# A change to a kernel

A Trainium2 kernel in raw Bass. Each change is traced through the code before it is run; then its result is given, and at the end why.

## The inputs

From the reference program:

~~~python
kernel_name = 'mk_dlrm_tower_d1_rec_r8_031a1e'
~~~

The reference program's inputs, by name, type and shape:

~~~text
dense_ctx: float32 [1024, 16]
ids: int32 [1024, 16]
tbl_0: float32 [1000, 256]
tbl_1: float32 [1250, 256]
tbl_2: float32 [1250, 256]
tbl_3: float32 [1000, 256]
tbl_4: float32 [1000, 256]
tbl_5: float32 [1000, 256]
tbl_6: float32 [1250, 256]
tbl_7: float32 [12500, 256]
tbl_8: float32 [1000, 256]
tbl_9: float32 [1250, 256]
tbl_10: float32 [12500, 256]
tbl_11: float32 [1250, 256]
tbl_12: float32 [12500, 256]
tbl_13: float32 [12500, 256]
tbl_14: float32 [12500, 256]
tbl_15: float32 [12500, 256]
W_top1: float32 [64, 512]
b_top1: float32 [512]
W_top2: float32 [512, 256]
b_top2: float32 [256]
W_top3: float32 [256, 1]
L0_rec_Ws: float32 [3, 16, 256]
L0_rec_bs: float32 [3, 16]
~~~

## The kernel

This version passes the check below.

~~~python
from contextlib import ExitStack
import concourse.bass as bass
from concourse import mybir
ALU = mybir.AluOpType
ACT = mybir.ActivationFunctionType
F32 = mybir.dt.float32
I32 = mybir.dt.int32
AX_X = mybir.AxisListType.X
P = 128
B = 1024
F = 16
E = 256
HALVES = E // P
FE = HALVES * P
TILES = B // P
STEPS = F // 2
LAYERS = 3
CTX = 16
H_IN = LAYERS * F + CTX
H1 = 512
H2 = 256
MAIN = [4 * j for j in range(STEPS)]
RING = sum(MAIN[:STEPS - 1])
SLOT = [sum(MAIN[:j]) if j < STEPS - 1 else MAIN[1] + MAIN[2] for j in range(STEPS)]
GROUP = 4
GROUP_SLOT = [SLOT[j] + GROUP * i for j in range(STEPS) for i in range(MAIN[j] // GROUP)]
ROUNDS = len(GROUP_SLOT) // 4
ROUND_STEP = [min(j for j in range(STEPS) if sum(MAIN[:j + 1]) >= 4 * GROUP * (r + 1)) for r in range(ROUNDS)]
DIAG_ROUND = ROUNDS - 2
ODD_ROUND = ROUNDS + 1
N_ROUND = ROUNDS + 2
BANKS = 5
BANK_OF_PRODUCTS = [(0, 0), (0, 1), (1, 0), (1, 1), (2, 0), (2, 1), (3, 1)]
BANK_ROUND = [1, 3, 6, 7, ODD_ROUND]
BANK_COLS = [GROUP * P] * 4 + [2 * P]
SUM_SLOTS = sum(BANK_COLS) // P
POOL_G_FIRST = [0] * STEPS
POOL_G = [0, 0, 1, 1, 2, 2, 2, 2]
POOL_G_LAST = [0, 1, 2, 3, 3, 4, 4, 4]
GATHERED_AT = [[], [], [0], [1, 2], [3], [4], [], [5, 6, 7]]
N_DVE = STEPS
N_POOL = sum(g > 0 for g in POOL_G)
XBANKS = 4
ACC_OF_BANK = [0, 1, 1, 0, 1]
ACC_OF_PT = 0
SETUP_STEPS = 10
SHARED = 6
def pool_features(t):
    if isinstance(t, int) and t in (0, TILES - 1):
        return POOL_G_LAST if t else POOL_G_FIRST
    return POOL_G
def pool_count(t, j):
    if isinstance(t, int) and t == 0:
        return 0
    return N_POOL * (t - 1) + sum(g > 0 for g in pool_features(t)[:j + 1])
def place(r):
    return r if r < DIAG_ROUND else r + 1
def last_round(slots):
    groups = [i for i, s in enumerate(GROUP_SLOT) if s in slots]
    return place(max(i for i in groups if i < (sum(MAIN[:STEPS - 1]) // GROUP)) // 4)
def last_round_any(slots):
    return place(max(i for i, s in enumerate(GROUP_SLOT) if s in slots) // 4)
def build(nc, dense_ctx, ids, tables, W_top1, b_top1, W_top2, b_top2, W_top3, Ws, bs, out):
    with ExitStack() as ctx:
        def sb(name, shape, dt=F32):
            return ctx.enter_context(nc.sbuf_tensor(name, shape, dt))
        def ps(name, shape, dt=F32):
            return ctx.enter_context(nc.psum_tensor(name, shape, dt))
        def sem(name):
            return ctx.enter_context(nc.semaphore(name))
        idx = sb("idx", [P, 2, F], I32)
        rows = sb("rows", [P, F, E])
        xt = sb("xt", [P, 2, F, FE])
        prod = sb("prod", [P, RING, FE])
        diag = sb("diag", [P, F, FE])
        odd = sb("odd", [P, STEPS, FE])
        relu0 = sb("relu0", [P, SUM_SLOTS, P])
        pt = sb("pt", [P, GROUP * P])
        y = sb("y", [P, 2, F // 4, F // 2, 4 * F])
        h = sb("h", [P, 2, P])
        ident = sb("ident", [P, P])
        fold = sb("fold", [P, 2 * F])
        z0_part = sb("z0_part", [P, P])
        second = sb("second", [P, 1])
        w_rows = sb("w_rows", [LAYERS * F, E])
        w0 = sb("w0", [P, HALVES, 2, 2 * F])
        w0_half = sb("w0_half", [P, HALVES, 2 * F])
        w12 = sb("w12", [P, HALVES, 2 * F])
        bias_all = sb("bias_all", [P, LAYERS * F])
        bias_masked = sb("bias_masked", [P, F])
        bias0 = sb("bias0", [P, 1])
        bias0_2nd = sb("bias0_2nd", [P, 1])
        bias_bank = sb("bias_bank", [P, 3])
        vec_rows = sb("vec_rows", [8, P])
        vec = sb("vec", [P, 8])
        w1 = sb("w1", [H_IN, H1])
        w2 = sb("w2", [P, H1 // P, H2])
        h_t = sb("h_t", [H_IN, P])
        hid1 = sb("hid1", [P, H1 // P, P])
        hid2 = sb("hid2", [P, H2 // P, P])
        score = sb("score", [1, B])
        x_ps = [ps(f"x_ps{i}", [P, 2, FE]) for i in range(XBANKS)]
        acc = [ps(f"acc{i}", [P, GROUP * P]) for i in range(2)]
        p_ps = ps("p_ps", [P, F // 4, 2, F, 4])
        mlp = ps("mlp", [P, H1])
        idx_loaded = [sem(f"idx_loaded{i}") for i in range(2)]
        ctx_loaded = [sem(f"ctx_loaded{i}") for i in range(2)]
        weights_loaded = sem("weights_loaded")
        rows_landed = [sem(f"rows_landed{j}") for j in range(STEPS)]
        zeroed = sem("zeroed")
        ident_ready = sem("ident_ready")
        setup_turned = sem("setup_turned")
        setup_copied = sem("setup_copied")
        setup_step = sem("setup_step")
        turned = sem("turned")
        copied = sem("copied")
        squared = sem("squared")
        dve_mult = sem("dve_mult")
        pool_mult = sem("pool_mult")
        odd_mult = sem("odd_mult")
        rounds_done = sem("rounds_done")
        projected = sem("projected")
        relued = sem("relued")
        pt_copied = sem("pt_copied")
        z0_summed = sem("z0_summed")
        z0_copied = sem("z0_copied")
        z0_folded = sem("z0_folded")
        z0_ready = sem("z0_ready")
        p_ready = sem("p_ready")
        y_ready = sem("y_ready")
        y_summed = sem("y_summed")
        y_shared = sem("y_shared")
        h_turned = sem("h_turned")
        h_copied = sem("h_copied")
        hid1_ready = sem("hid1_ready")
        hid1_relued = sem("hid1_relued")
        hid2_ready = sem("hid2_ready")
        hid2_relued = sem("hid2_relued")
        zero_ready = sem("zero_ready")
        score_ready = sem("score_ready")
        score_copied = sem("score_copied")
        out_written = sem("out_written")
        ids_t = ids.rearrange("(t p) f -> t p f", p=P)
        ctx_t = dense_ctx.rearrange("(t p) c -> t p c", p=P)
        def need(eng, semaphore, value):
            if not isinstance(value, int) or value > 0:
                eng.wait_ge(semaphore, value)
        def over_tiles(eng, tile):
            for t in range(3):
                tile(t, t % 2)
            with eng.Fori(0, (TILES - 4) // 2) as pair:
                tile(2 * pair + 3, 1)
                tile(2 * pair + 4, 0)
            tile(TILES - 1, (TILES - 1) % 2)
        def loads(t, parity):
            return 8 * (t - parity) + 16
        def free_slots(eng, t, j):
            slots = range(SLOT[j], SLOT[j] + MAIN[j])
            if j == STEPS - 1:
                eng.wait_ge(rounds_done, N_ROUND * t + last_round(slots) + 1)
            elif not is_first(t):
                eng.wait_ge(rounds_done, N_ROUND * (t - 1) + last_round_any(slots) + 1)
        def is_first(t):
            return isinstance(t, int) and t == 0
        def is_last(t):
            return isinstance(t, int) and t == TILES - 1
        def exists(t):
            return not isinstance(t, int) or 0 <= t < TILES
        def mlp_bank(t):
            return acc[1] if is_last(t) else mlp
        block = ctx.enter_context(nc.Block())
        @block.sync
        def _(sp):
            sp.dma_start(idx[:, 0, :], ids_t[0]).then_inc(idx_loaded[0], 16)
            sp.dma_start(idx[:, 1, :], ids_t[1]).then_inc(idx_loaded[1], 16)
            sp.dma_start(w_rows[:, :], Ws.rearrange("l o e -> (l o) e")).then_inc(weights_loaded, 16)
            sp.dma_start(vec_rows[0:4, :], b_top1.rearrange("(c p) -> c p", p=P)).then_inc(weights_loaded, 16)
            sp.dma_start(vec_rows[4:6, :], b_top2.rearrange("(c p) -> c p", p=P)).then_inc(weights_loaded, 16)
            sp.dma_start(vec_rows[6:8, :], W_top3.rearrange("(c p) o -> c (p o)", p=P)).then_inc(weights_loaded, 16)
            sp.dma_start(bias_all[:, :], bs.rearrange("l o -> (l o)").partition_broadcast(P)).then_inc(weights_loaded, 16)
            sp.dma_start(w1[:, :], W_top1).then_inc(weights_loaded, 16)
            sp.dma_start(w2[:, :, :], W_top2.rearrange("(c p) n -> p c n", p=P)).then_inc(weights_loaded, 16)
            sp.dma_start(h[:, 0, LAYERS * F:H_IN], ctx_t[0]).then_inc(ctx_loaded[0], 16)
            sp.dma_start(h[:, 1, LAYERS * F:H_IN], ctx_t[1]).then_inc(ctx_loaded[1], 16)
            def load_idx(t, parity):
                sp.wait_ge(turned, STEPS * (t - 1))
                sp.dma_start(idx[:, parity, :], ids_t[t]).then_inc(idx_loaded[parity], 16)
            def load_ctx(t, parity):
                sp.wait_ge(h_turned, t - 1)
                sp.dma_start(h[:, parity, LAYERS * F:H_IN], ctx_t[t]).then_inc(ctx_loaded[parity], 16)
            load_idx(2, 0)
            load_idx(3, 1)
            with sp.Fori(0, TILES // 2 - 2) as pair:
                for parity in range(2):
                    load_idx(2 * pair + 4 + parity, parity)
                    load_ctx(2 * pair + 2 + parity, parity)
            load_ctx(TILES - 2, 0)
            load_ctx(TILES - 1, 1)
            sp.wait_ge(score_copied, TILES)
            sp.dma_start(out.rearrange("b o -> o b"), score[:, :]).then_inc(out_written, 16)
            sp.wait_ge(out_written, 16)
        @block.gpsimd
        def _(pool):
            pool.memset(ident[:, :], 0.0).then_inc(zeroed, 1)
            pool.wait_ge(zeroed, 1)
            pool.affine_select(out=ident[:, :], in_=ident[:, :], compare_op=ALU.not_equal, fill=1.0,
                               base=0, pattern=[[-1, P]], channel_multiplier=1).then_inc(ident_ready, 1)
            def gather(parity, j):
                for f in (2 * j, 2 * j + 1):
                    pool.indirect_dma_start(
                        out=rows[:, f, :], out_offset=None, in_=tables[f],
                        in_offset=bass.IndirectOffsetOnAxis(ap=idx[:, parity, f:f + 1], axis=0),
                    ).then_inc(rows_landed[j], 16)
            def multiply(t, parity, j):
                pool.wait_ge(copied, STEPS * t + j + 1)
                free_slots(pool, t, j)
                n = pool_features(t)[j]
                new_x = xt[:, parity, 2 * j:2 * j + 2, :]
                old_x = xt[:, parity, 0:n, :]
                out_ = prod[:, SLOT[j]:SLOT[j] + MAIN[j], :].rearrange("p (f g) e -> p f g e", f=2)[:, :, 0:n, :]
                if n == 1:
                    pool.tensor_tensor(out_[:, :, 0, :], old_x.to_broadcast([P, 2, FE]), new_x,
                                       ALU.mult).then_inc(pool_mult, 1)
                else:
                    pool.tensor_tensor(out_, old_x.unsqueeze(1).to_broadcast([P, 2, n, FE]),
                                       new_x.unsqueeze(2).to_broadcast([P, 2, n, FE]),
                                       ALU.mult).then_inc(pool_mult, 1)
            def multiply_odd(t, parity):
                pool.wait_ge(copied, STEPS * t + STEPS)
                need(pool, rounds_done, N_ROUND * t)
                by_pair = xt[:, parity, :, :].rearrange("p (j two) e -> p j two e", two=2)
                pool.tensor_tensor(odd[:, :, :], by_pair[:, :, 0, :], by_pair[:, :, 1, :],
                                   ALU.mult).then_inc(odd_mult, 1)
            def tile(t, parity):
                for j in range(STEPS):
                    if j == 2 and exists(t + 1):
                        pool.wait_ge(idx_loaded[1 - parity], loads(t + 1, 1 - parity))
                    if pool_features(t)[j]:
                        multiply(t, parity, j)
                    if j == STEPS - 1 and not is_first(t):
                        multiply_odd(t, parity)
                    if exists(t + 1):
                        for g in GATHERED_AT[j]:
                            if is_first(t):
                                pool.wait_ge(turned, g + 1)
                            gather(1 - parity, g)
                if is_first(t):
                    multiply_odd(t, parity)
            pool.wait_ge(idx_loaded[0], 16)
            for j in range(STEPS):
                gather(0, j)
            over_tiles(pool, tile)
        @block.scalar
        def _(act):
            act.wait_ge(setup_step, 2)
            act.wait_ge(setup_turned, 1)
            for half in range(HALVES):
                turned_w = mlp[:, half * 64:half * 64 + LAYERS * F]
                act.copy(w0[:, half, 0, 0:F], turned_w[:, 0:F])
                act.copy(w0[:, half, 1, F:2 * F], turned_w[:, 0:F])
                act.mul(w0_half[:, half, 0:F], turned_w[:, 0:F], 0.5)
                act.copy(w12[:, half, :], turned_w[:, F:3 * F])
            act.copy(vec[:, :], mlp[:, P:P + 8]).then_inc(setup_copied, 1)
            def features(t, parity, j):
                act.wait_ge(turned, STEPS * t + j + 1)
                if j == 0 and exists(t - 2):
                    act.wait_ge(projected, t - 1)
                    act.wait_ge(odd_mult, t - 1)
                act.copy(xt[:, parity, 2 * j:2 * j + 2, :], x_ps[j % XBANKS][:, :, :]).then_inc(copied, 1)
            def squares(t, parity, q):
                if q == 0:
                    need(act, rounds_done, N_ROUND * (t - 1) + DIAG_ROUND + 1 if exists(t - 1) else 0)
                act.wait_ge(copied, STEPS * t + 2 * q + 2)
                act.activation(diag[:, 4 * q:4 * q + 4, :], xt[:, parity, 4 * q:4 * q + 4, :],
                               ACT.Square).then_inc(squared, 1)
            def relu_bank(t, k):
                act.wait_ge(rounds_done, N_ROUND * t + BANK_ROUND[k] + 1)
                if k == 0 and exists(t - 1):
                    act.wait_ge(z0_summed, t)
                n = BANK_COLS[k] // P
                act.activation(relu0[:, GROUP * k:GROUP * k + n, :].rearrange("p n b -> p (n b)"),
                               acc[ACC_OF_BANK[k]][:, 0:BANK_COLS[k]], ACT.Relu,
                               bias=bias_bank[:, max(k - 2, 0):max(k - 2, 0) + 1], scale=2.0).then_inc(relued, 1)
            def copy_pt(t):
                act.wait_ge(projected, t + 1)
                need(act, p_ready, t)
                act.copy(pt[:, :], acc[ACC_OF_PT][:, :]).then_inc(pt_copied, 1)
            def copy_z0_part(t):
                act.wait_ge(z0_summed, t + 1)
                act.copy(z0_part[:, :], mlp[:, 0:P]).then_inc(z0_copied, 1)
            def copy_z0(t, parity):
                act.wait_ge(z0_folded, t + 1)
                act.wait_ge(ctx_loaded[parity], loads(t, parity))
                act.copy(h[:, parity, 0:F], mlp[:, 0:F]).then_inc(z0_ready, 1)
            def sum_layer(t, parity, layer, half, outputs=F // 2):
                act.wait_ge(y_ready, 4 * t + 2 * (layer - 1) + half + 1)
                for i in range(outputs):
                    o = layer * F + half * (F // 2) + i
                    last = act.activation(y[:, half, :, i, :], y[:, half, :, i, :], ACT.Relu,
                                          bias=bias_all[:, o:o + 1], accum_out=h[:, parity, o:o + 1])
                last.then_inc(y_summed, 1)
            def copy_h(t):
                act.wait_ge(h_turned, t + 1)
                act.copy(h_t[:, :], mlp_bank(t)[0:H_IN, 0:P]).then_inc(h_copied, 1)
            def relu_hid1(t):
                act.wait_ge(hid1_ready, t + 1)
                for c in range(H1 // P):
                    last = act.activation(hid1[:, c, :], mlp_bank(t)[:, c * P:(c + 1) * P], ACT.Relu, bias=vec[:, c:c + 1])
                last.then_inc(hid1_relued, 1)
            def relu_hid2(t):
                act.wait_ge(hid2_ready, t + 1)
                for c in range(H2 // P):
                    last = act.activation(hid2[:, c, :], mlp_bank(t)[:, c * P:(c + 1) * P], ACT.Relu, bias=vec[:, 4 + c:5 + c])
                last.then_inc(hid2_relued, 1)
            def copy_score(t):
                act.wait_ge(score_ready, t + 1)
                act.copy(score[:, bass.ts(t, P)], mlp_bank(t)[0:1, 0:P]).then_inc(score_copied, 1)
            def tile(t, parity):
                one, two, three = exists(t - 1), exists(t - 2), exists(t - 3)
                other = 1 - parity
                features(t, parity, 3)
                features(t, parity, 4)
                if three:
                    copy_h(t - 3)
                if one:
                    relu_bank(t - 1, 2)
                if two:
                    sum_layer(t - 2, parity, 1, 1)
                features(t, parity, 5)
                if three:
                    relu_hid1(t - 3)
                if one:
                    relu_bank(t - 1, 3)
                features(t, parity, 6)
                if one:
                    relu_bank(t - 1, 4)
                features(t, parity, 7)
                if three:
                    relu_hid2(t - 3)
                squares(t, parity, 0)
                if three:
                    copy_score(t - 3)
                if two:
                    sum_layer(t - 2, parity, 2, 0)
                if exists(t + 1):
                    features(t + 1, other, 0)
                squares(t, parity, 1)
                if one:
                    copy_z0_part(t - 1)
                if two:
                    sum_layer(t - 2, parity, 2, 1)
                if exists(t + 1):
                    features(t + 1, other, 1)
                relu_bank(t, 0)
                squares(t, parity, 2)
                if exists(t + 1):
                    features(t + 1, other, 2)
                if one:
                    copy_z0(t - 1, other)
                squares(t, parity, 3)
                relu_bank(t, 1)
                if is_last(t):
                    copy_h(t - 2)
                copy_pt(t)
                if one:
                    sum_layer(t - 1, other, 1, 0)
            def finish(t, parity):
                other = 1 - parity
                relu_hid1(t - 2)
                sum_layer(t - 1, other, 1, 1)
                relu_hid2(t - 2)
                relu_bank(t, 2)
                copy_score(t - 2)
                relu_bank(t, 3)
                relu_bank(t, 4)
                sum_layer(t - 1, other, 2, 0)
                sum_layer(t - 1, other, 2, 1, F // 2 - SHARED)
                copy_h(t - 1)
                sum_layer(t, parity, 1, 0)
                sum_layer(t, parity, 1, 1, F // 2 - SHARED)
                relu_hid1(t - 1)
                sum_layer(t, parity, 2, 0)
                relu_hid2(t - 1)
                sum_layer(t, parity, 2, 1, F // 2 - SHARED)
                copy_score(t - 1)
                copy_h(t)
                relu_hid1(t)
                relu_hid2(t)
                copy_score(t)
            for j in range(3):
                features(0, 0, j)
            act.wait_ge(setup_step, SETUP_STEPS)
            over_tiles(act, tile)
            finish(TILES - 1, (TILES - 1) % 2)
        @block.vector
        def _(dve):
            dve.memset(w0[:, :, :, :], 0.0).then_inc(setup_step, 1)
            dve.memset(w0_half[:, :, :], 0.0).then_inc(setup_step, 1)
            dve.memset(h[:, :, H_IN:P], 0.0)
            dve.memset(fold[:, F:2 * F], 0.0)
            steps = [2]
            def link(instruction):
                instruction.then_inc(setup_step, 1)
                steps[0] += 1
                dve.wait_ge(setup_step, steps[0])
            dve.wait_ge(ident_ready, 1)
            dve.wait_ge(weights_loaded, 16 * 7)
            link(dve.tensor_reduce(fold[:, 0:F], ident[:, :].rearrange("p (k o) -> p o k", o=F), AX_X, ALU.add))
            link(dve.tensor_reduce(second[:, :], ident[:, :].rearrange("p (k o) -> p k o", o=2 * F)[:, :, F:2 * F],
                                   mybir.AxisListType.XY, ALU.add))
            link(dve.tensor_tensor(bias_masked[:, :], fold[:, 0:F], bias_all[:, 0:F], ALU.mult))
            link(dve.tensor_reduce(bias0[:, :], bias_masked[:, :], AX_X, ALU.add))
            link(dve.tensor_tensor(bias0_2nd[:, :], bias0[:, :], second[:, :], ALU.mult))
            link(dve.tensor_scalar(bias_bank[:, 0:1], bias0[:, :], 2.0, None, ALU.mult))
            link(dve.tensor_tensor(bias_bank[:, 1:2], bias0[:, :], bias0_2nd[:, :], ALU.add))
            link(dve.scalar_tensor_tensor(out=bias_bank[:, 2:3], in0=bias0_2nd[:, :], scalar=-2.0,
                                          in1=bias_bank[:, 0:1], op0=ALU.mult, op1=ALU.add))
            assert steps[0] == SETUP_STEPS
            def multiply(t, parity, j):
                dve.wait_ge(copied, STEPS * t + j + 1)
                free_slots(dve, t, j)
                g0, g1 = pool_features(t)[j], 2 * j
                n = g1 - g0
                out_ = prod[:, SLOT[j]:SLOT[j] + MAIN[j], :].rearrange("p (f g) e -> p f g e", f=2)[:, :, g0:g1, :]
                if j < STEPS - 1:
                    a = xt[:, parity, g0:g1, :].unsqueeze(1).to_broadcast([P, 2, n, FE])
                    b = x_ps[j % XBANKS][:, :, :].unsqueeze(2).to_broadcast([P, 2, n, FE])
                    dve.tensor_tensor(out_, a, b, ALU.mult).then_inc(dve_mult, 1)
                else:
                    for f in range(2):
                        b = x_ps[j % XBANKS][:, f:f + 1, :].to_broadcast([P, n, FE])
                        dve.tensor_tensor(out_[:, f, :, :], xt[:, parity, g0:g1, :], b, ALU.mult).then_inc(dve_mult, 1)
            def copy_z0_part(t):
                dve.wait_ge(z0_summed, t + 1)
                dve.tensor_copy(z0_part[:, :], mlp[:, 0:P]).then_inc(z0_copied, 1)
            def copy_z0(t, parity):
                dve.wait_ge(z0_folded, t + 1)
                dve.wait_ge(ctx_loaded[parity], loads(t, parity))
                dve.tensor_copy(h[:, parity, 0:F], mlp[:, 0:F]).then_inc(z0_ready, 1)
            def scale_layer(t, parity, layer, half):
                if layer == 1 and half == 0:
                    dve.wait_ge(z0_ready, t + 1)
                    dve.wait_ge(p_ready, t + 1)
                if layer == 1:
                    need(dve, y_summed, 4 * t - 1 + half if exists(t - 1) else 0)
                if layer == 2 and half == 0:
                    dve.wait_ge(y_summed, 4 * t + 2)
                    if is_last(t):
                        dve.wait_ge(y_shared, 2)
                ho = F // 2
                a = p_ps[:, :, layer - 1, half * ho:(half + 1) * ho, :].rearrange("p c o i -> p c (o i)")
                b = h[:, parity, (layer - 1) * F:layer * F]
                dve.tensor_tensor(y[:, half, :, :, :].rearrange("p c o (i g) -> p c (o i) g", g=F),
                                  a.unsqueeze(3).to_broadcast([P, F // 4, ho * 4, F]),
                                  b.unsqueeze(1).unsqueeze(1).to_broadcast([P, F // 4, ho * 4, F]),
                                  ALU.mult).then_inc(y_ready, 1)
            def share_layer(t, parity, layer):
                dve.wait_ge(zero_ready, 1)
                dve.wait_ge(y_ready, 4 * t + 2 * layer)
                for i in range(F // 2 - SHARED, F // 2):
                    o = layer * F + F // 2 + i
                    last = dve.scalar_tensor_tensor(out=y[:, 1, :, i, :], in0=y[:, 1, :, i, :],
                                                    scalar=bias_all[:, o:o + 1],
                                                    in1=zero.unsqueeze(1).to_broadcast([P, F // 4, 4 * F]),
                                                    op0=ALU.add, op1=ALU.max, accum_out=h[:, parity, o:o + 1])
                last.then_inc(y_shared, 1)
            def tile(t, parity):
                one, two = exists(t - 1), exists(t - 2)
                other = 1 - parity
                if two:
                    scale_layer(t - 2, parity, 1, 1)
                multiply(t, parity, 1)
                multiply(t, parity, 2)
                multiply(t, parity, 3)
                if two:
                    scale_layer(t - 2, parity, 2, 0)
                multiply(t, parity, 4)
                if two:
                    scale_layer(t - 2, parity, 2, 1)
                multiply(t, parity, 5)
                multiply(t, parity, 6)
                if one:
                    scale_layer(t - 1, other, 1, 0)
                if is_last(t):
                    scale_layer(t - 1, other, 1, 1)
                multiply(t, parity, 7)
            def finish(t, parity):
                other = 1 - parity
                dve.memset(zero, 0.0).then_inc(zero_ready, 1)
                scale_layer(t - 1, other, 2, 0)
                scale_layer(t - 1, other, 2, 1)
                share_layer(t - 1, other, 2)
                copy_z0_part(t)
                copy_z0(t, parity)
                scale_layer(t, parity, 1, 0)
                scale_layer(t, parity, 1, 1)
                share_layer(t, parity, 1)
                scale_layer(t, parity, 2, 0)
                scale_layer(t, parity, 2, 1)
                share_layer(t, parity, 2)
            zero = x_ps[0][:, 0, 0:1]
            over_tiles(dve, tile)
            finish(TILES - 1, (TILES - 1) % 2)
        @block.tensor
        def _(pe):
            pe.wait_ge(weights_loaded, 16 * 7)
            pe.wait_ge(ident_ready, 1)
            for half in range(HALVES):
                pe.transpose(mlp[:, half * 64:half * 64 + LAYERS * F], w_rows[:, half * P:(half + 1) * P],
                             ident[0:LAYERS * F, 0:LAYERS * F])
            pe.transpose(mlp[:, P:P + 8], vec_rows[:, :], ident[0:8, 0:8]).then_inc(setup_turned, 1)
            def turn(t, j):
                pe.wait_ge(rows_landed[j], 32 * t + 32)
                if j >= XBANKS or exists(t - 1):
                    before = t if j >= XBANKS else t - 1
                    jb = (j - XBANKS) % STEPS
                    pe.wait_ge(copied, STEPS * before + jb + 1)
                    if jb > 0:
                        pe.wait_ge(dve_mult, N_DVE * before + (jb if jb < STEPS - 1 else N_DVE))
                for f in range(2):
                    for half in range(HALVES):
                        last = pe.transpose(x_ps[j % XBANKS][:, f, half * P:(half + 1) * P],
                                            rows[:, 2 * j + f, half * P:(half + 1) * P], ident[:, :])
                last.then_inc(turned, 1)
            def bank_free(t, k):
                if k == 0:
                    need(pe, relued, BANKS * (t - 1) + 4 if exists(t - 1) else 0)
                elif k == 1:
                    need(pe, relued, BANKS * t)
                elif k == 2:
                    pe.wait_ge(relued, BANKS * t + 2)
                elif k == 3:
                    pe.wait_ge(pt_copied, t + 1)
                elif k == 4:
                    pe.wait_ge(relued, BANKS * t + 3)
            def contract(t, k, second_half, groups, weights, cols):
                for half in range(HALVES):
                    for c in range(4):
                        last = pe.matmul(acc[ACC_OF_BANK[k]][32 * c:32 * c + 32, 0:cols], weights[:, half, :],
                                         groups[c][:, :, half * P:(half + 1) * P],
                                         start=(not second_half and half == 0),
                                         stop=((second_half or k == BANKS - 1) and half == HALVES - 1),
                                         tile_position=(0, 32 * c))
                last.then_inc(rounds_done, 1)
            def product_round(t, r):
                j = ROUND_STEP[r]
                bank, second_half = BANK_OF_PRODUCTS[r]
                pe.wait_ge(dve_mult, N_DVE * t + (N_DVE if r == ROUNDS - 1 else j))
                need(pe, pool_mult, pool_count(t, j))
                if not second_half:
                    bank_free(t, bank)
                groups = [prod[:, GROUP_SLOT[4 * r + c]:GROUP_SLOT[4 * r + c] + GROUP, :] for c in range(4)]
                contract(t, bank, second_half, groups, w0[:, :, second_half, :], GROUP * P)
            def diag_round(t):
                pe.wait_ge(squared, 4 * t + 4)
                bank_free(t, 3)
                contract(t, 3, 0, [diag[:, 4 * c:4 * c + 4, :] for c in range(4)], w0_half, GROUP * P)
            def odd_round(t):
                pe.wait_ge(odd_mult, t + 1)
                bank_free(t, 4)
                contract(t, 4, 0, [odd[:, 2 * c:2 * c + 2, :] for c in range(4)], w0[:, :, 0, :], 2 * P)
            def project(t, parity):
                pe.wait_ge(copied, STEPS * t + STEPS)
                pe.wait_ge(relued, BANKS * t + 1)
                for half in range(HALVES):
                    for c in range(4):
                        last = pe.matmul(acc[ACC_OF_PT][32 * c:32 * c + 32, :], w12[:, half, :],
                                         xt[:, parity, 4 * c:4 * c + 4, half * P:(half + 1) * P],
                                         start=(half == 0), stop=(half == HALVES - 1), tile_position=(0, 32 * c))
                last.then_inc(projected, 1)
            def turn_pt(t):
                pe.wait_ge(pt_copied, t + 1)
                need(pe, y_ready, 4 * t)
                for i in range(4):
                    last = pe.transpose(p_ps[:, :, :, :, i].rearrange("p c l o -> p (c l o)"),
                                        pt[:, i * P:(i + 1) * P], ident[:, :])
                last.then_inc(p_ready, 1)
            def sum_z0(t):
                pe.wait_ge(relued, BANKS * (t + 1))
                if exists(t - 2):
                    pe.wait_ge(score_copied, t - 1)
                for n in range(SUM_SLOTS):
                    c = n % 4
                    last = pe.matmul(mlp[32 * c:32 * c + 32, 0:P], fold[:, :], relu0[:, n, :],
                                     start=(n < 4), stop=(n >= SUM_SLOTS - 4), tile_position=(0, 32 * c))
                last.then_inc(z0_summed, 1)
            def fold_z0(t):
                pe.wait_ge(z0_copied, t + 1)
                pe.matmul(mlp[:, 0:F], z0_part[:, :], fold[:, 0:F], start=True, stop=True).then_inc(z0_folded, 1)
            def turn_h(t, parity, newest):
                pe.wait_ge(ctx_loaded[parity], loads(t, parity))
                pe.wait_ge(y_summed, 4 * t + 4)
                if is_last(t):
                    pe.wait_ge(y_shared, 3)
                elif isinstance(t, int) and t == TILES - 2:
                    pe.wait_ge(y_shared, 1)
                pe.wait_ge(z0_ready, newest + 1)
                pe.transpose(mlp_bank(t)[:, 0:P], h[:, parity, :], ident[:, :]).then_inc(h_turned, 1)
            def top1(t):
                pe.wait_ge(h_copied, t + 1)
                for c in range(H1 // P):
                    last = pe.matmul(mlp_bank(t)[:, c * P:(c + 1) * P], w1[:, c * P:(c + 1) * P], h_t[:, :],
                                     start=True, stop=True)
                last.then_inc(hid1_ready, 1)
            def top2(t):
                pe.wait_ge(hid1_relued, t + 1)
                for m in range(H2 // P):
                    for c in range(H1 // P):
                        last = pe.matmul(mlp_bank(t)[:, m * P:(m + 1) * P], w2[:, c, m * P:(m + 1) * P], hid1[:, c, :],
                                         start=(c == 0), stop=(c == H1 // P - 1))
                last.then_inc(hid2_ready, 1)
            def top3(t):
                pe.wait_ge(hid2_relued, t + 1)
                for c in range(H2 // P):
                    last = pe.matmul(mlp_bank(t)[0:1, 0:P], vec[:, 6 + c:7 + c], hid2[:, c, :],
                                     start=(c == 0), stop=(c == H2 // P - 1))
                last.then_inc(score_ready, 1)
            def tile(t, parity):
                one, two, three = exists(t - 1), exists(t - 2), exists(t - 3)
                turn(t, 3)
                turn(t, 4)
                if one:
                    product_round(t - 1, 6)
                turn(t, 5)
                if three:
                    top1(t - 3)
                turn(t, 6)
                if one:
                    odd_round(t - 1)
                if three:
                    top2(t - 3)
                turn(t, 7)
                product_round(t, 0)
                if three:
                    top3(t - 3)
                if exists(t + 1):
                    turn(t + 1, 0)
                if one:
                    sum_z0(t - 1)
                product_round(t, 1)
                if exists(t + 1):
                    turn(t + 1, 1)
                if one:
                    turn_pt(t - 1)
                product_round(t, 2)
                if exists(t + 1):
                    turn(t + 1, 2)
                if one:
                    fold_z0(t - 1)
                product_round(t, 3)
                if is_last(t):
                    turn_h(t - 2, parity, t - 1)
                project(t, parity)
                if is_last(t):
                    top1(t - 2)
                product_round(t, 4)
                if two and not is_last(t):
                    turn_h(t - 2, parity, t - 1)
                diag_round(t)
                if not is_last(t):
                    product_round(t, 5)
            def finish(t, parity):
                top2(t - 2)
                product_round(t, 5)
                top3(t - 2)
                product_round(t, 6)
                odd_round(t)
                sum_z0(t)
                fold_z0(t)
                turn_pt(t)
                turn_h(t - 1, 1 - parity, t)
                top1(t - 1)
                top2(t - 1)
                top3(t - 1)
                turn_h(t, parity, t)
                top1(t)
                top2(t)
                top3(t)
            for j in range(3):
                turn(0, j)
            pe.wait_ge(setup_copied, 1)
            pe.wait_ge(setup_step, SETUP_STEPS)
            over_tiles(pe, tile)
            finish(TILES - 1, (TILES - 1) % 2)
_TABLES = [f"tbl_{f}" for f in range(F)]
_INS = ["dense_ctx", "ids", *_TABLES, "W_top1", "b_top1", "W_top2", "b_top2", "W_top3", "L0_rec_Ws", "L0_rec_bs"]
def kernel(**inputs):
    import numpy as np
    import concourse.bacc as bacc
    from concourse.bass_utils import run_bass_kernel_spmd
    nc = bacc.Bacc("TRN2", target_bir_lowering=False, num_devices=1)
    arrays, args = {}, {}
    for name in _INS:
        a = np.ascontiguousarray(inputs[name])
        arrays[f"in_{name}"] = a
        args[name] = nc.dram_tensor(f"in_{name}", a.shape, mybir.dt.from_np(a.dtype), kind="ExternalInput").ap()
    out = nc.dram_tensor("out", (B, 1), F32, kind="ExternalOutput").ap()
    build(nc, args["dense_ctx"], args["ids"], [args[n] for n in _TABLES], args["W_top1"], args["b_top1"],
          args["W_top2"], args["b_top2"], args["W_top3"], args["L0_rec_Ws"], args["L0_rec_bs"], out)
    r = run_bass_kernel_spmd(nc, [arrays], core_ids=[0])
    return r.results[0]["out"]
~~~

## The check

Each version is built for the chip and then run in the instruction-level simulator with its race detector on. The run must end, and the outputs must be finite and agree with the reference within bounds. A version can fail by a data race, a semaphore race, a deadlock, NaN or inf, wrong values, a read of memory that it has not written, or a refusal by the build. The simulator fills memory that was never written with NaN and refuses most reads of bytes that still belong to an earlier tile.

## Change 1, to the kernel above

~~~diff
--- before.py
+++ after.py
@@ -44,7 +44,7 @@
 ACC_OF_BANK = [0, 1, 1, 0, 1]
 ACC_OF_PT = 0
 SETUP_STEPS = 10
-SHARED = 6
+SHARED = 5
 def pool_features(t):
     if isinstance(t, int) and t in (0, TILES - 1):
         return POOL_G_LAST if t else POOL_G_FIRST
@@ -103,6 +103,7 @@
         acc = [ps(f"acc{i}", [P, GROUP * P]) for i in range(2)]
         p_ps = ps("p_ps", [P, F // 4, 2, F, 4])
         mlp = ps("mlp", [P, H1])
+        late_banks = [bank[:, :, :].rearrange("p f e -> p (f e)") for bank in x_ps[1:4]]
         idx_loaded = [sem(f"idx_loaded{i}") for i in range(2)]
         ctx_loaded = [sem(f"ctx_loaded{i}") for i in range(2)]
         weights_loaded = sem("weights_loaded")
@@ -167,7 +168,9 @@
         def exists(t):
             return not isinstance(t, int) or 0 <= t < TILES
         def mlp_bank(t):
-            return acc[1] if is_last(t) else mlp
+            if isinstance(t, int) and t >= TILES - 3:
+                return late_banks[t - (TILES - 3)]
+            return mlp
         block = ctx.enter_context(nc.Block())
         @block.sync
         def _(sp):
@@ -303,15 +306,15 @@
                 act.wait_ge(h_turned, t + 1)
                 act.copy(h_t[:, :], mlp_bank(t)[0:H_IN, 0:P]).then_inc(h_copied, 1)
             def relu_hid1(t):
-                act.wait_ge(hid1_ready, t + 1)
                 for c in range(H1 // P):
-                    last = act.activation(hid1[:, c, :], mlp_bank(t)[:, c * P:(c + 1) * P], ACT.Relu, bias=vec[:, c:c + 1])
-                last.then_inc(hid1_relued, 1)
+                    act.wait_ge(hid1_ready, H1 // P * t + c + 1)
+                    act.activation(hid1[:, c, :], mlp_bank(t)[:, c * P:(c + 1) * P], ACT.Relu,
+                                   bias=vec[:, c:c + 1]).then_inc(hid1_relued, 1)
             def relu_hid2(t):
-                act.wait_ge(hid2_ready, t + 1)
                 for c in range(H2 // P):
-                    last = act.activation(hid2[:, c, :], mlp_bank(t)[:, c * P:(c + 1) * P], ACT.Relu, bias=vec[:, 4 + c:5 + c])
-                last.then_inc(hid2_relued, 1)
+                    act.wait_ge(hid2_ready, H2 // P * t + c + 1)
+                    act.activation(hid2[:, c, :], mlp_bank(t)[:, c * P:(c + 1) * P], ACT.Relu,
+                                   bias=vec[:, 4 + c:5 + c]).then_inc(hid2_relued, 1)
             def copy_score(t):
                 act.wait_ge(score_ready, t + 1)
                 act.copy(score[:, bass.ts(t, P)], mlp_bank(t)[0:1, 0:P]).then_inc(score_copied, 1)
@@ -349,35 +352,34 @@
                     copy_z0_part(t - 1)
                 if two:
                     sum_layer(t - 2, parity, 2, 1)
+                if one:
+                    copy_z0(t - 1, other)
                 if exists(t + 1):
                     features(t + 1, other, 1)
                 relu_bank(t, 0)
                 squares(t, parity, 2)
                 if exists(t + 1):
                     features(t + 1, other, 2)
-                if one:
-                    copy_z0(t - 1, other)
                 squares(t, parity, 3)
                 relu_bank(t, 1)
-                if is_last(t):
-                    copy_h(t - 2)
                 copy_pt(t)
                 if one:
                     sum_layer(t - 1, other, 1, 0)
             def finish(t, parity):
                 other = 1 - parity
-                relu_hid1(t - 2)
+                relu_bank(t, 2)
                 sum_layer(t - 1, other, 1, 1)
-                relu_hid2(t - 2)
-                relu_bank(t, 2)
-                copy_score(t - 2)
+                copy_h(t - 2)
                 relu_bank(t, 3)
                 relu_bank(t, 4)
+                relu_hid1(t - 2)
                 sum_layer(t - 1, other, 2, 0)
                 sum_layer(t - 1, other, 2, 1, F // 2 - SHARED)
+                relu_hid2(t - 2)
                 copy_h(t - 1)
                 sum_layer(t, parity, 1, 0)
                 sum_layer(t, parity, 1, 1, F // 2 - SHARED)
+                copy_score(t - 2)
                 relu_hid1(t - 1)
                 sum_layer(t, parity, 2, 0)
                 relu_hid2(t - 1)
@@ -416,20 +418,19 @@
             link(dve.scalar_tensor_tensor(out=bias_bank[:, 2:3], in0=bias0_2nd[:, :], scalar=-2.0,
                                           in1=bias_bank[:, 0:1], op0=ALU.mult, op1=ALU.add))
             assert steps[0] == SETUP_STEPS
-            def multiply(t, parity, j):
+            def multiply(t, parity, j, feature=None):
                 dve.wait_ge(copied, STEPS * t + j + 1)
                 free_slots(dve, t, j)
                 g0, g1 = pool_features(t)[j], 2 * j
                 n = g1 - g0
                 out_ = prod[:, SLOT[j]:SLOT[j] + MAIN[j], :].rearrange("p (f g) e -> p f g e", f=2)[:, :, g0:g1, :]
-                if j < STEPS - 1:
+                if feature is None:
                     a = xt[:, parity, g0:g1, :].unsqueeze(1).to_broadcast([P, 2, n, FE])
                     b = x_ps[j % XBANKS][:, :, :].unsqueeze(2).to_broadcast([P, 2, n, FE])
                     dve.tensor_tensor(out_, a, b, ALU.mult).then_inc(dve_mult, 1)
                 else:
-                    for f in range(2):
-                        b = x_ps[j % XBANKS][:, f:f + 1, :].to_broadcast([P, n, FE])
-                        dve.tensor_tensor(out_[:, f, :, :], xt[:, parity, g0:g1, :], b, ALU.mult).then_inc(dve_mult, 1)
+                    b = x_ps[j % XBANKS][:, feature:feature + 1, :].to_broadcast([P, n, FE])
+                    dve.tensor_tensor(out_[:, feature, :, :], xt[:, parity, g0:g1, :], b, ALU.mult).then_inc(dve_mult, 1)
             def copy_z0_part(t):
                 dve.wait_ge(z0_summed, t + 1)
                 dve.tensor_copy(z0_part[:, :], mlp[:, 0:P]).then_inc(z0_copied, 1)
@@ -479,19 +480,22 @@
                     scale_layer(t - 2, parity, 2, 1)
                 multiply(t, parity, 5)
                 multiply(t, parity, 6)
+                if is_last(t):
+                    multiply(t, parity, 7, 0)
                 if one:
                     scale_layer(t - 1, other, 1, 0)
-                if is_last(t):
-                    scale_layer(t - 1, other, 1, 1)
-                multiply(t, parity, 7)
+                if not is_last(t):
+                    multiply(t, parity, 7, 0)
+                multiply(t, parity, 7, 1)
             def finish(t, parity):
                 other = 1 - parity
                 dve.memset(zero, 0.0).then_inc(zero_ready, 1)
+                scale_layer(t - 1, other, 1, 1)
                 scale_layer(t - 1, other, 2, 0)
+                copy_z0_part(t)
                 scale_layer(t - 1, other, 2, 1)
+                copy_z0(t, parity)
                 share_layer(t - 1, other, 2)
-                copy_z0_part(t)
-                copy_z0(t, parity)
                 scale_layer(t, parity, 1, 0)
                 scale_layer(t, parity, 1, 1)
                 share_layer(t, parity, 1)
@@ -578,7 +582,7 @@
             def sum_z0(t):
                 pe.wait_ge(relued, BANKS * (t + 1))
                 if exists(t - 2):
-                    pe.wait_ge(score_copied, t - 1)
+                    pe.wait_ge(score_copied, t - 2 if is_last(t) else t - 1)
                 for n in range(SUM_SLOTS):
                     c = n % 4
                     last = pe.matmul(mlp[32 * c:32 * c + 32, 0:P], fold[:, :], relu0[:, n, :],
@@ -594,24 +598,25 @@
                     pe.wait_ge(y_shared, 3)
                 elif isinstance(t, int) and t == TILES - 2:
                     pe.wait_ge(y_shared, 1)
-                pe.wait_ge(z0_ready, newest + 1)
+                if mlp_bank(t) is mlp:
+                    pe.wait_ge(z0_ready, newest + 1)
                 pe.transpose(mlp_bank(t)[:, 0:P], h[:, parity, :], ident[:, :]).then_inc(h_turned, 1)
             def top1(t):
                 pe.wait_ge(h_copied, t + 1)
                 for c in range(H1 // P):
-                    last = pe.matmul(mlp_bank(t)[:, c * P:(c + 1) * P], w1[:, c * P:(c + 1) * P], h_t[:, :],
-                                     start=True, stop=True)
-                last.then_inc(hid1_ready, 1)
+                    pe.matmul(mlp_bank(t)[:, c * P:(c + 1) * P], w1[:, c * P:(c + 1) * P], h_t[:, :],
+                              start=True, stop=True).then_inc(hid1_ready, 1)
             def top2(t):
-                pe.wait_ge(hid1_relued, t + 1)
                 for m in range(H2 // P):
                     for c in range(H1 // P):
+                        if m == 0:
+                            pe.wait_ge(hid1_relued, H1 // P * t + c + 1)
                         last = pe.matmul(mlp_bank(t)[:, m * P:(m + 1) * P], w2[:, c, m * P:(m + 1) * P], hid1[:, c, :],
                                          start=(c == 0), stop=(c == H1 // P - 1))
-                last.then_inc(hid2_ready, 1)
+                    last.then_inc(hid2_ready, 1)
             def top3(t):
-                pe.wait_ge(hid2_relued, t + 1)
                 for c in range(H2 // P):
+                    pe.wait_ge(hid2_relued, H2 // P * t + c + 1)
                     last = pe.matmul(mlp_bank(t)[0:1, 0:P], vec[:, 6 + c:7 + c], hid2[:, c, :],
                                      start=(c == 0), stop=(c == H2 // P - 1))
                 last.then_inc(score_ready, 1)
@@ -638,21 +643,17 @@
                 if one:
                     sum_z0(t - 1)
                 product_round(t, 1)
+                if one:
+                    turn_pt(t - 1)
+                product_round(t, 2)
+                if one:
+                    fold_z0(t - 1)
                 if exists(t + 1):
                     turn(t + 1, 1)
-                if one:
-                    turn_pt(t - 1)
-                product_round(t, 2)
                 if exists(t + 1):
                     turn(t + 1, 2)
-                if one:
-                    fold_z0(t - 1)
                 product_round(t, 3)
-                if is_last(t):
-                    turn_h(t - 2, parity, t - 1)
                 project(t, parity)
-                if is_last(t):
-                    top1(t - 2)
                 product_round(t, 4)
                 if two and not is_last(t):
                     turn_h(t - 2, parity, t - 1)
@@ -660,14 +661,16 @@
                 if not is_last(t):
                     product_round(t, 5)
             def finish(t, parity):
+                product_round(t, 5)
+                product_round(t, 6)
+                turn_h(t - 2, parity, t - 1)
+                odd_round(t)
+                top1(t - 2)
+                sum_z0(t)
                 top2(t - 2)
-                product_round(t, 5)
-                top3(t - 2)
-                product_round(t, 6)
-                odd_round(t)
-                sum_z0(t)
                 fold_z0(t)
                 turn_pt(t)
+                top3(t - 2)
                 turn_h(t - 1, 1 - parity, t)
                 top1(t - 1)
                 top2(t - 1)
~~~

### Trace

1. Hunks, in order.
 - `SHARED` 6→5: the split of `y[:, 1]` and `h` columns between ACT and DVE.
 - `late_banks` = `x_ps[1..3]` flattened; `mlp_bank(t)` returns them for t = 5, 6, 7 and `mlp` otherwise.
 - `relu_hid1`/`relu_hid2`: one wait and one increment per 128-column chunk.
 - ACT `tile`: `copy_z0` earlier, last tile's `copy_h(t-2)` removed. ACT `finish` is reordered.
 - DVE `multiply` takes `feature`; step 7 becomes two calls. DVE `finish` has `scale_layer(6,1,1)` moved in, and both z0 copies before `share_layer(6,2)`.
 - `sum_z0`: last tile waits `score_copied` 5.
 - `turn_h`: `z0_ready` only for `mlp`.
 - `top1`/`top2`/`top3`: chunk increments and waits.
 - PE `tile` and `finish` are reordered.

2. Split of the shared sums. ACT takes `outputs = F // 2 - SHARED` = 3, i = 0..2. DVE takes `range(F // 2 - SHARED, F // 2)` = 3..7. Together they cover 8 outputs, and the slices are disjoint. This is consistent.

3. Which tiles use late banks? The loop tiles are t = 3..6 and symbolic; they reach `turn_h(t-2)` = 1..4 and `top1(t-3)` = 0..3, all on `mlp`. Tile 7 runs `top1(4)`, also on `mlp`. Tiles 5, 6, 7 run only in `finish`. The `isinstance` test picks the right bank each time.

4. Are `x_ps[1..3]` free at `turn_h(5)`? PE first passes `product_round(7,6)`, which waits `dve_mult` 8*7+8 = 64. DVE increments are 6 (steps 1..6) plus 2 per tile, so 64 means that its reads are over. `project` waited `copied` 64, which ends ACT's reads. `zero` is in `x_ps[0]`, a separate bank. Free.

5. Does `product_round(t,5)` survive the split? It waits 8t+7. Its groups 20..23 are the last of step 6 and slots 0..11 of step 7; feature 0 covers slots 0..13. `multiply(.., 7, 0)` is the seventh increment. Covered.

6. Deadlock from moving `fold_z0` ahead of `turn(t+1,1)`? ACT `copy_z0(t-1)` now stands before `features(t+1,1)`. PE reaches `fold_z0(t-1)` after round 2, which needs `dve_mult` 8t+5, `relued` 5t and the pool's step 5. ACT issues `relu_bank(t-1,4)` before `features(t,7)`, and `copy_z0_part(t-1)` before `copy_z0`. DVE reaches step 5 after `scale_layer(t-2,2,0)`, whose `y_summed` 4(t-2)+2 comes from an earlier ACT sum. PE then turns 1 and 2 with `copied` 8t+6, 8t+7 and `dve_mult` 8t+5, 8t+6, all before the z0 wait on DVE. There is no cycle. First tile: `one` is false, nothing is added.

7. Last tile. `multiply(7,7,0)` waits `rounds_done` 63+3 = 66, which round 2 gives. `scale_layer(6,1,0)` waits `z0_ready` 7, `p_ready` 7, `y_summed` 23; all come in tile 7. `scale_layer(6,2,0)` waits `y_summed` 26, from ACT's `sum_layer(6,1,1)` after `relu_bank(7,2)`, which needs `rounds_done` 63+6+1 = 70, round 5. Round 5 needs `dve_mult` 63 only. ACT's `copy_h(5)` needs `turn_h(5)`, which follows round 6, free after `relu_bank` 2 in bank terms. ACT's `relu_bank(7,4)` waits 72, the odd round, issued before `top1(5)`. It closes.

8. `sum_z0(7)` waits `score_copied` 5, tile 4's score, the last in `mlp`. Could it overwrite `mlp[:, 0:F]` before `copy_z0(6)` reads? DVE waited `z0_ready` 7 before `multiply(7,7,1)`, whose increment gives the 64 that PE waited for. Ordered.

9. DVE `finish`: `share_layer(6,2)` writes `y[:, 1, :, 3..7]`, and `scale_layer(7,1,1)` later overwrites them. Earlier, `copy_z0(7)` followed the share, and `z0_ready` 8 covered it. Now the copy precedes it, and the remaining waits (`z0_ready` 8, `p_ready` 8, `y_summed` 27 and 28) do not name the share. This is a write after write on one strict FIFO engine. The Trainium skill's VectorE page warns of same-engine read-after-write and does not settle this pair. It stays a secondary doubt.

10. Chunk counts. `hid1_ready` and `hid1_relued` rise 4 per tile, waits are 4t+c+1; `hid2_*` rise 2, waits 2t+c+1. In `top2`, m = 0 waits chunk c before using `hid1[:, c]`; by m = 1 all four have been seen. Bytes of chunk 0 are overwritten after its relu, chunk 1 after all four. The byte ranges are sound.

11. And the bank? `mlp` is [P, 512] fp32 = 2048 bytes, exactly one bank; so is each late bank. `top1` runs
 `pe.matmul(mlp_bank(t)[:, c * P:(c + 1) * P], ...).then_inc(hid1_ready, 1)`
 with no wait between chunks. At t = 0 (tile 3) chunk 0 raises `hid1_ready` to 1; ACT passes `act.wait_ge(hid1_ready, 1)` and reads columns 0..127 on 128 partitions. PE at the same time writes columns 128..255 of the same bank and the same quadrants. Nothing orders the two. Formerly the single increment sat on the fourth matmul.

12. The reverse direction is also open. `top2` passes `hid1_relued` 1 at c = 0 and writes `mlp[:, 0:128]` while ACT may read chunks 1..3. In `top2`, the m = 0 increment frees ACT to read while m = 1 writes. `top3` at c = 0 writes row 0 while ACT may read chunk 1.

13. The Trainium skill's PSUM page, in its part on bank collisions, states that a TensorE write and a ScalarE read in one bank and quadrant collide even at disjoint columns, and that ordering must be by bank. Does the passing code keep this? `features` reads `x_ps` only after the fourth transpose, DVE reads it after `copied`, and `relu_bank` waits for its last round. Every traced cross-engine pair there was ordered per bank; the new chunks break that.

14. Other chunk uses: `copy_h` and `copy_score` still wait for the whole result. New reads of `late_banks` follow their PE writes. No operand becomes illegal, and nothing is newly allocated.

15. Weighing. Deadlock, counts, values and freed banks close. The first fault met is the PE write against the ACT read in `mlp`'s one bank, at `top1(0)` and `relu_hid1(0)` in tile 3, unordered in every tile afterwards. The `y` overwrite in `finish` is weaker and later. The forecast is a data race reported as a PSUM bank conflict; the remaining chance of a pass lies in a detector that compares bytes only.

Verdict before the run: it fails with a data race (chance of passing: 30 in 100).

### Result

The version failed with a data race.

~~~text
PsumBankConflict: PSUM bank conflict (core 0): Activation READ(mlp) and the earlier PE WRITE(mlp) both use PSUM bank 7, partitions 0-31, and nothing orders them: the earlier instruction is PE instruction #406 and engine Activation is only synchronized with PE instructions through #403.
Prior Instruction I-2257 :  PE Matmult out=[dt.float32@mlp_set+384:[[512, 128], [1, 128]]] in=[dt.float32@h_t_set:[[128, 64], [1, 128]], dt.float32@w1_set+384:[[512, 64], [1, 128]]] start_tensor_calc=True stop_tensor_calc=True tile_size=(64, 128) tile_position=(0, 0)  update:S[hid1_ready]++1
Current Instruction I-851 : ACT Activation wait:S[hid1_ready]>=R[Activation_tmp_848] out=[dt.float32@hid1_set:[[512, 128], [1, 128]]] in=[dt.float32@mlp_set:[[512, 128], [1, 128]], dt.float32@vec_set:[[8, 128], [1, 1]], 1, 0] func=ActivationFunctionType.Relu  update:S[hid1_relued]++1
~~~

## Trying a fix

Step 11 found it: PE #406 (`w1_set+384`) writes `mlp`, bank 7, while Activation is synchronized only through #403. Each reader or writer must await all chunks; step 12's three waits need it too. Step 9's lost order likely needs `y_shared` 1.

~~~diff
--- before.py
+++ after.py
@@ -308,10 +308,10 @@
             def relu_hid1(t):
                 for c in range(H1 // P):
-                    act.wait_ge(hid1_ready, H1 // P * t + c + 1)
+                    act.wait_ge(hid1_ready, H1 // P * (t + 1))
                     act.activation(hid1[:, c, :], mlp_bank(t)[:, c * P:(c + 1) * P], ACT.Relu,
                                    bias=vec[:, c:c + 1]).then_inc(hid1_relued, 1)
             def relu_hid2(t):
                 for c in range(H2 // P):
-                    act.wait_ge(hid2_ready, H2 // P * t + c + 1)
+                    act.wait_ge(hid2_ready, H2 // P * (t + 1))
                     act.activation(hid2[:, c, :], mlp_bank(t)[:, c * P:(c + 1) * P], ACT.Relu,
                                    bias=vec[:, 4 + c:5 + c]).then_inc(hid2_relued, 1)
@@ -445,4 +445,6 @@
                 if layer == 1:
                     need(dve, y_summed, 4 * t - 1 + half if exists(t - 1) else 0)
+                    if is_last(t) and half == 1:
+                        dve.wait_ge(y_shared, 1)
                 if layer == 2 and half == 0:
                     dve.wait_ge(y_summed, 4 * t + 2)
@@ -611,5 +613,5 @@
                     for c in range(H1 // P):
                         if m == 0:
-                            pe.wait_ge(hid1_relued, H1 // P * t + c + 1)
+                            pe.wait_ge(hid1_relued, H1 // P * (t + 1))
                         last = pe.matmul(mlp_bank(t)[:, m * P:(m + 1) * P], w2[:, c, m * P:(m + 1) * P], hid1[:, c, :],
                                          start=(c == 0), stop=(c == H1 // P - 1))
@@ -617,5 +619,5 @@
             def top3(t):
                 for c in range(H2 // P):
-                    pe.wait_ge(hid2_relued, H2 // P * t + c + 1)
+                    pe.wait_ge(hid2_relued, H2 // P * (t + 1))
                     last = pe.matmul(mlp_bank(t)[0:1, 0:P], vec[:, 6 + c:7 + c], hid2[:, c, :],
                                      start=(c == 0), stop=(c == H2 // P - 1))
~~~

Increments stay at four and two per tile, so waits for `4 * (t + 1)` and `2 * (t + 1)` are reachable and separate PE from ACT on the whole bank. Every counted increment comes from a loop with no wait on its reader, so no cycle arises. `share_layer(6, 2)` precedes the added `y_shared` wait. The remaining risk is a hidden fault in the reordered last tile, which the first stop did not reach; its traced orders close. Chance of passing: 86 in 100.

The patched version passed the check.

The run confirms that whole-bank waits remove the reported conflict; the patched version was not run on a chip. The patch cures it, giving up the per-chunk overlap between PE and ACT. No run tested the `y_shared` wait or step 12's three waits alone. "No wait on its reader" is false if the reader is taken as the engine: `top2` waits on ACT through `hid1_relued` and `relu_hid1` on PE through `hid1_ready`. Each of these waits is for earlier work, so no cycle arises.

## Why change 1 failed

The deciding rule is on the Trainium skill's PSUM page: different engines must be ordered per bank and quadrant. Before the change, one increment on the last matmul or activation of each stage kept that order.

A chip could be harmed too, where the two accesses overlap in time: the PSUM page reports a TensorE write against a ScalarE read in one bank and quadrant as `PSUM_COLLISION`, with mostly wrong data for the reader.

The trace in hindsight. The forecast was right, and step 11 decided it.

Step 7 is false in "free after `relu_bank` 2 in bank terms" for round 6. Round 6 is a second half and calls no `bank_free`; its bank was opened by `diag_round` through `pt_copied`. The wait for `relued` 5t+3 belongs to `odd_round`. The same step is also false in "Round 5 needs `dve_mult` 63 only": `product_round` also waits for `pool_mult` through `need(pe, pool_mult, pool_count(t, j))`, and for round 5 that count includes the Pool engine's multiply of step 7. That multiply waits for `copied` 64 and `rounds_done` 66, which do not depend on round 5, so the step's conclusion stands.

Step 12's reverse conflicts follow from the same rule, but no run showed them. Step 9's doubt about `y` is not settled by the message. The patched version does not have it, since `dve.wait_ge(y_shared, 1)` now precedes the multiply of `scale_layer(7, 1, 1)`. Whether the checker would object without that wait was not run.

To carry over. When one completion signal for several matmuls is split into one per chunk, check whether the chunks share a PSUM bank and quadrant. Disjoint columns do not permit PE to write while ACT reads, in either direction of the handoff.
